# A change to a kernel

A Trainium2 kernel in raw Bass. Each change is traced through the code before it is run; then its result is given, and at the end why.

## The inputs

From the reference program:

~~~python
kernel_name = 'mk_audio_tower_d1_tok_audfeat512_r4_81dd2d'
~~~

The reference program's inputs, by name, type and shape:

~~~text
x: float32 [32, 125, 24]
L0_tok_W: float32 [128, 120]
L0_tok_b: float32 [128]
L0_tok_gamma: float32 [128]
L0_tok_beta: float32 [128]
L0_attn_Wq: float32 [128, 128]
L0_attn_bq: float32 [128]
L0_attn_Wk: float32 [128, 128]
L0_attn_bk: float32 [128]
L0_attn_Wv: float32 [128, 128]
L0_attn_bv: float32 [128]
L0_attn_Wo: float32 [128, 128]
L0_attn_bo: float32 [128]
L0_ffn_gate_w: float32 [16, 128]
L0_ffn_re_w1: float32 [16, 128, 512]
L0_ffn_re_b1: float32 [16, 512]
L0_ffn_re_w2: float32 [16, 512, 128]
L0_ffn_re_b2: float32 [16, 128]
L0_ffn_se_w1: float32 [2, 128, 512]
L0_ffn_se_b1: float32 [2, 512]
L0_ffn_se_w2: float32 [2, 512, 128]
L0_ffn_se_b2: float32 [2, 128]
~~~

## The kernel

This version passes the check below. Parts that the changes do not touch are left out, as marked.

~~~python
from contextlib import ExitStack
import concourse.bass as bass
from concourse import mybir
P = 128
F32 = mybir.dt.float32
ALU = mybir.AluOpType
ACT = mybir.ActivationFunctionType
AX = mybir.AxisListType
COLUMNS = [("tok_b", 1), ("tok_gamma", 1), ("tok_beta", 1), ("bk", 2), ("b1", 8), ("bv", 1)]
WIDE = [("wk", 256), ("wqv", 256), ("wo", 128), ("gate", 16), ("ident", 128), ("head_of", 16),
        ("before", 128), ("every", 128), ("before_e", 256), ("bq", 128), ("numbers", 136), ("item_no", 128),
        ("spare_no", 136), ("difference", 128)]
# ... lines 13 to 23 left out
def build(nc, xT, tok_w, columns, wide, rows, re_w1, re_w2, se_w1, se_w2, re_b2, se_b2, re_b1, out):
    D, B, T = xT.shape
    CTX = tok_w.shape[0] // D
    S = T - CTX + 1
    C = tok_w.shape[1]
    H, DH = 8, 16
    HP = 2 * DH
    G = H * HP // P
    E, _, F = re_w1.shape
# ... lines 33 to 35 left out
    K = 4
    CB = 4
    NCH = B // CB
    QR = P // CB
    CW = CB * S
    N = B * S
    TS = P
# ... lines 43 to 53 left out
    with ExitStack() as ctx:
        def sb(name, shape):
            return ctx.enter_context(nc.sbuf_tensor(name, shape, F32))
        def sem(name):
            return ctx.enter_context(nc.semaphore(name))
# ... lines 59 to 65 left out
        xt_all = sb("xt_all", [P, B, S])
        store = sb("store", [P, B * C])
        hid_t = store[:, 0:B * S].rearrange("p (b s) -> p b s", b=B)
        x2_all = store[0:S, :].rearrange("p (b c) -> p b c", b=B)
        y_all = sb("y_all", [S, B, C])
# ... lines 71 to 74 left out
        st_all = sb("st_all", [S, B, 6])
        mean1 = sb("mean1", [S, B])
        mean2 = sb("mean2", [S, B])
        half_gap = sb("half_gap", [S, B])
        std1 = sb("std1", [S, B])
        rstd1 = sb("rstd1", [S, B])
        std2 = sb("std2", [S, B])
        rstd2 = sb("rstd2", [S, B])
        shift2 = sb("shift2", [S, B])
# ... lines 84 to 108 left out
        BE = B * E
        pick = w_flat[0:S, 0:K * BE].rearrange("s (k b e) -> s k b e", k=K, b=B)
        logits, left, hit = (w_flat[0:S, (K + n) * BE:(K + n + 1) * BE].rearrange("s (b e) -> s b e", b=B)
# ... lines 112 to 114 left out
        chosen = h_flat[0:S, 0:BE].rearrange("s (b e) -> s b e", b=B)
        counts, upto = (h_flat[0:S, n * BE:(n + 1) * BE].rearrange("s (e b) -> s e b", e=E) for n in (1, 2))
        top = sb("top", [S, B, 8])
        place = ctx.enter_context(nc.sbuf_tensor("place", [S, B, 8], mybir.dt.uint32))
        expert_k = sb("expert_k", [S, K, B])
# ... lines 120 to 122 left out
        gate_v = sb("gate_v", [S, K, B])
# ... lines 124 to 148 left out
        shared = x2_all
        back = w_flat[0:S, 0:8 * K * C].rearrange("s (n b k c) -> s n b k c", n=4, b=2, k=K)
        tokens = nc.dram_tensor("tokens", [N, C], F32, kind="Internal").ap()
        results = nc.dram_tensor("results", [1 + K * N + NT * TS, C], F32, kind="Internal").ap()
        ident = wide_sb[:, wide_at["ident"][0]:wide_at["ident"][1]]
        ident_s = ident[0:S, 0:S]
# ... lines 155 to 157 left out
        gate_w = wide_sb[:, wide_at["gate"][0]:wide_at["gate"][1]]
        head_of = wide_sb[:, wide_at["head_of"][0]:wide_at["head_of"][1]].rearrange("p (g h) -> p g h", g=G)
        before = wide_sb[0:S, wide_at["before"][0]:wide_at["before"][0] + S]
        every = wide_sb[0:S, wide_at["every"][0]:wide_at["every"][0] + S]
        before_e = wide_sb[0:S, wide_at["before_e"][0]:wide_at["before_e"][1]].rearrange("p (e f) -> p e f", e=E)
        numbers = wide_sb[:, wide_at["numbers"][0]:wide_at["numbers"][1]]
# ... lines 164 to 167 left out
        bo = rows_sb[0:1, row_at["bo"][0]:row_at["bo"][1]]
        ones = rows_sb[0:1, row_at["ones"][0]:row_at["ones"][0] + S]
        def column(name, n=0):
# ... lines 171 to 176 stand in the diff
        tokw_in = sem("tokw_in")
        params_in = sem("params_in")
        w_in = sem("w_in")
# ... lines 180 to 192 left out
        var1 = sem("var1")
        std1_ok = sem("std1_ok")
        rstd1_ok = sem("rstd1_ok")
        ln_step = sem("ln_step")
        ln_sum = sem("ln_sum")
        h2_kept = sem("h2_kept")
# ... lines 199 to 231 left out
        h2_mv = sem("h2_mv")
        var2 = sem("var2")
        std2_ok = sem("std2_ok")
        rstd2_ok = sem("rstd2_ok")
        x2_sb = sem("x2_sb")
        shift_ok = sem("shift_ok")
        x2_act = sem("x2_act")
        x2t_psum = sem("x2t_psum")
        x2t_sb = sem("x2t_sb")
        lg_psum = sem("lg_psum")
        lg_sb = sem("lg_sb")
        top_sb = sem("top_sb")
        place_sb = sem("place_sb")
        expert_sb = sem("expert_sb")
        pick_sb = sem("pick_sb")
# ... lines 247 to 249 left out
        gstep = sem("gstep")
        diff_sb = sem("diff_sb")
        g_diff = sem("g_diff")
# ... lines 253 to 260 left out
        chosen_ok = sem("chosen_ok")
# ... lines 262 to 281 left out
        part = sem("part")
# ... lines 283 to 288 left out
        def after(eng, s, n, most=B, per=1):
            n = count(n, most)
            if n is not None:
                eng.wait_ge(s, n * per if per != 1 else n)
# ... lines 293 to 336 left out
        def _(sp):
            steps = xT.rearrange("d b t -> d (b t)")
# ... lines 339 to 354 left out
            with sp.Fori(0, NCH) as c:
                sp.wait_ge(x2_sb, c * 2 + 2)
                sp.wait_ge(x2_act, c * 2 + 2)
                sp.dma_start(tokens.rearrange("(b s) c -> s b c", s=S)[:, bass.ts(c, CB), :],
                             x2_all[:, bass.ts(c, CB), :]).then_inc(tokens_out, 16)
# ... lines 360 to 374 left out
            with sp.Fori(0, NCH) as c:
                sp.wait_ge(y_done, c + 1)
                sp.dma_start(out.rearrange("b t c -> t b c")[:, bass.ts(c, CB), :],
                             y_all[:, bass.ts(c, CB), :]).then_inc(stored, 16)
            sp.wait_ge(stored, 16 * NCH)
        W_ALL = 16 * (E // 4 * (1 + FB) + 3)
        @block.gpsimd
        def _(pool):
# ... lines 383 to 389 left out
            def residual(b, p):
# ... lines 391 to 394 left out
                if lives(b - 5):
                    pool.wait_ge(h2_sb, b - 4)
                    nc.gpsimd.tensor_copy(y_all[:, b - 5, :], h2[:, 1 - p, :]).then_inc(h2_kept, 1)
# ... lines 398 to 400 left out
            for k in range(K):
                nc.gpsimd.tensor_tensor(pick[:, k, :, :], pick[:, k, :, :],
                                        gate_v[:, k, :].unsqueeze(2).broadcast_to([S, B, E]),
                                        ALU.mult).then_inc(weighed, 1)
            pool.wait_ge(weighed, 2)
            nc.gpsimd.tensor_tensor(comb[:, :, 0:E], pick[:, 0, :, :], pick[:, 1, :, :], ALU.add).then_inc(comb_ok, 1)
            for k in range(2, K):
                pool.wait_ge(weighed, k + 1)
                pool.wait_ge(comb_ok, k - 1)
                nc.gpsimd.tensor_tensor(comb[:, :, 0:E], comb[:, :, 0:E], pick[:, k, :, :],
                                        ALU.add).then_inc(comb_ok, 1)
            pool.wait_ge(tokens_out, 16 * NCH)
# ... lines 413 to 431 left out
        def _(pe):
            pe.wait_ge(tokw_in, 32)
            windows = frames.rearrange("p (b t) -> p b t", b=B)
            def tok_chunk(c, p):
                after(pe, tok_sb, c - 1, NCH)
                nc.tensor.matmul(ps[:, p, 0:CW], tokw_sb[:, :], windows[:, c * CB:(c + 1) * CB, 0:S],
                                 start=True, stop=True).then_inc(tok_psum, 1)
            for c in range(NCH):
                if c % (NCH // 2) == 0:
                    pe.wait_ge(frames_in[c // (NCH // 2)], 16 * CTX)
                tok_chunk(c, c % 2)
            pe.wait_ge(params_in, 32)
            for c in range(NCH):
                pe.wait_ge(yt_sb, c + 1)
                after(pe, y_sb, c - 1)
                for s in range(CB):
                    mm = nc.tensor.transpose(ps[0:S, 2 + c % 2, s * C:(s + 1) * C],
                                             yt[:, c % 2, s * S:(s + 1) * S], ident)
                mm.then_inc(y_psum, 1)
            nc.tensor.matmul(ps[0:1, M1, 0:C], column("bv"), wo, start=True, stop=False)
            nc.tensor.matmul(ps[0:1, M1, 0:C], ones[0:1, 0:1], bo, start=False, stop=True).then_inc(bo_psum, 1)
# ... lines 453 to 458 stand in the diff
                    for s, n, per in ((x_t_sb, x, 1), (k_sb, k, G), (q_t_sb, q, 1), (o_t_sb, o, 1)):
                        if n is not None:
                            after(pe, s, n, per=per)
# ... lines 462 to 465 left out
                def scores(half):
# ... lines 467 to 472 left out
                    for j in (2 * half, 2 * half + 1):
                        for g in range(G):
                            rows_j = slice(HP * j, HP * j + HP)
                            mm = nc.tensor.matmul(ps[0:S, j, g * S:(g + 1) * S], q_t[rows_j, (r + 1) % 2, g, :],
                                                  k_t[rows_j, (r + 1) % 4, g, :], start=True, stop=True)
                    mm.then_inc(s_psum, 1)
                def turn_prob(half):
# ... lines 480 to 485 left out
                    for n in range(4):
                        mm = nc.tensor.transpose(ps[0:S, 4 + half, n * S:(n + 1) * S],
                                                 prob[:, r % 2, half, n, :], ident_s)
                    mm.then_inc(p_t_psum, 1)
                def outputs(g):
# ... lines 491 to 495 left out
                    mm = nc.tensor.matmul(ps[:, 4 + g, 0:4 * S],
                                          v_pad[:, r, 4 * g:4 * g + 4, :].rearrange("s h d -> s (h d)"),
                                          probs[:, g, :, :], start=True, stop=True)
                    if g == G - 1:
                        mm.then_inc(pv_psum, 1)
                scores(0)
                if lives(i + 2):
                    b = i + 2
                    after(pe, k_sb, b + 1, per=G)
                    m1_free(*((None, None, None, b - 3) if steady else (b, b, b - 3, b - 3)))
                    nc.tensor.matmul(ps[0:S, M1, 0:2 * C], xlnt[:, r % 2, :], wqv,
                                     start=True, stop=True).then_inc(qv_psum, 1)
                    for g in range(G):
                        mm = nc.tensor.matmul(ps[0:S, M1, 2 * C:2 * C + H], k_t[:, (r + 2) % 4, g, :],
                                              head_of[:, g, :], start=(g == 0), stop=(g == G - 1))
                    mm.then_inc(ks_psum, 1)
                turn_prob(0)
                if lives(i + 3):
                    b = i + 3
                    pe.wait_ge(x_ln, b + 1)
                    m0_free(*((None, None, None, b - 4) if steady else (b, b, b - 1, b - 4)))
                    nc.tensor.transpose(ps[:, M0, 0:S], xln[:, (r + 3) % 2, :], ident_s).then_inc(x_t_psum, 1)
                scores(1)
                turn_prob(1)
                if lives(i - 1):
                    b = i - 1
                    pe.wait_ge(o_low, b + 1)
                    pe.wait_ge(o_high, b + 1)
                    m1_free(*((b + 4, b + 4, None, None) if steady else (b + 4, b + 4, b, b)))
# ... lines 525 to 530 stand in the diff
                    m0_free(*((None, None, None, None) if steady else (None, b, b - 1, b - 4)))
                    for g in range(G):
                        mm = nc.tensor.matmul(ps[:, M0, g * S:(g + 1) * S], wk[:, g, :], xlnt[:, (r + 3) % 2, :],
                                              start=True, stop=True)
                    mm.then_inc(k_psum, 1)
                outputs(0)
                if lives(i + 2):
                    b = i + 2
                    pe.wait_ge(q_scaled, b + 1)
                    m0_free(*((None, b + 2, None, None) if steady else (b + 2, b + 2, b, b - 3)))
                    for g in range(G):
                        mm = nc.tensor.transpose(ps[:, M0, g * S:(g + 1) * S],
                                                 qpad[:, r % 2, g * 4:(g + 1) * 4, :].rearrange("s h d -> s (h d)"),
                                                 ident_s)
                    mm.then_inc(q_t_psum, 1)
                if lives(i - 1):
                    b = i - 1
                    pe.wait_ge(o_sb, b + 1)
                    m0_free(*((None, None, None, None) if steady else (b + 5, b + 5, b + 3, b)))
# ... lines 550 to 555 stand in the diff
                    pe.wait_ge(o_t_sb, b + 1)
                    m1_free(*((None, None, None, None) if steady else (b + 4, b + 4, b + 1, b)))
                    nc.tensor.matmul(ps[0:S, M1, 0:C], o_t[:, (r + 3) % 2, :], wo,
                                     start=True, stop=True).then_inc(pr_psum, 1)
            slots(pe, slot)
            def up(c, e, fb):
                after(pe, f1_sb, c * (SH * FB) + (e * FB + fb - FB + 1), 10 ** 6)
                nc.tensor.matmul(ps[:, fb, 0:CW], w1_sb[:, e, fb * P:(fb + 1) * P],
                                 xt_all[:, bass.ts(c, CB), :], start=True, stop=True).then_inc(f1_psum, 1)
            def down(c, of):
                for s in of:
                    for e in range(SH):
# ... lines 568 to 571 left out
                        for fb in range(FB):
                            mm = nc.tensor.matmul(ps[0:S, 4, s * C:(s + 1) * C], act_t[:, e, fb, s * S:(s + 1) * S],
                                                  w2_sb[:, e, fb, :], start=(e == 0 and fb == 0),
                                                  stop=(e == SH - 1 and fb == FB - 1))
                if of[-1] == CB - 1:
                    mm.then_inc(f2_psum, 1)
            def chunk(c, between=None):
                for e in range(SH):
                    for fb in range(FB):
                        up(c, e, fb)
# ... lines 582 to 603 stand in the diff
                flat = chosen[:, :, :].rearrange("s b e -> s (b e)")
                nc.tensor.matmul(ps[0:S, 7, 0:B * E], every, flat, start=True, stop=True).then_inc(ranks_psum, 1)
                nc.tensor.matmul(ps[0:S, 6, 0:B * E], before, flat, start=True, stop=True).then_inc(ranks_psum, 1)
# ... lines 607 to 614 left out
            def item_step(n, p):
                pe.wait_ge(sign_sb, n + 1)
                pe.wait_ge(hot_sb, n + 1)
                start = isinstance(n, int) and n == 0
                stop = isinstance(n, int) and n == K * B - 1
# ... lines 620 to 627 left out
            def slot(i, r):
# ... lines 629 to 633 left out
                if has(i + 1):
# ... lines 635 to 640 left out
                    for fb in range(FB):
                        mm = nc.tensor.matmul(ps[:, 2 + q % 2, fb * TS:(fb + 1) * TS], w_t[:, q % 4, fb * P:(fb + 1) * P],
                                              xg_t[:, q % 4, :], start=True, stop=True)
                    mm.then_inc(up_psum, 1)
                if has(i):
                    pe.wait_ge(up_sb, i + 1)
                    after(pe, yg_sb, i - 1, NT)
                    for fb in range(FB):
                        at = F + FB + fb * C
                        mm = nc.tensor.matmul(ps[:, 4 + r % 2, 0:C], hg_t[:, r % 4, fb, :], w_t[:, r % 4, at:at + C],
                                              start=(fb == 0), stop=(fb == FB - 1))
                    mm.then_inc(down_psum, 1)
            slots_of_tiles(pe, slot)
            pe.wait_ge(yg_sb, NT)
            def turn_weights(m):
                pe.wait_ge(cb_sb, m + 1)
                after(pe, cbt_sb, m, 10 ** 6)
                for p in range(2):
                    mm = nc.tensor.transpose(ps[:, 5, p * S:(p + 1) * S],
                                             comb_b[:, p, :, :].rearrange("s b e -> s (b e)"), ident_s)
                mm.then_inc(cbt_psum, 1)
# ... lines 662 to 678 left out
        def _(act):
# ... lines 680 to 683 left out
            for c in range(NCH):
                act.wait_ge(tok_psum, c + 1)
                nc.scalar.activation(hid_t[:, c * CB:(c + 1) * CB, :].rearrange("p b s -> p (b s)"),
                                     ps[:, c % 2, 0:CW], ACT.Relu, bias=column("tok_b")).then_inc(tok_sb, 1)
            act.wait_ge(bn_var, 1)
            nc.scalar.activation(bn_t[:, 1:2], bn_t[:, 0:1], ACT.Sqrt).then_inc(bn_std, 1)
            act.wait_ge(bn_step, 5)
            for c in range(NCH + 1):
                if c < NCH:
                    after(act, y_psum, c - 1)
                    nc.scalar.activation(yt[:, c % 2, :], hid_t[:, c * CB:(c + 1) * CB, :].rearrange("p b s -> p (b s)"),
                                         ACT.Identity, scale=bn_t[:, 2:3], bias=bn_t[:, 3:4]).then_inc(yt_sb, 1)
                if c > 0:
                    act.wait_ge(y_psum, c)
                    nc.scalar.copy(y_all[:, (c - 1) * CB:c * CB, :].rearrange("s b c -> s (b c)"),
                                   ps[0:S, 3 - c % 2, 0:CB * C]).then_inc(y_sb, 1)
            act.wait_ge(var1, 1)
            nc.scalar.activation(std1[:, :], rstd1[:, :], ACT.Sqrt).then_inc(std1_ok, 1)
            act.wait_ge(params_in, 32)
            act.wait_ge(bo_psum, 1)
# ... lines 704 to 710 stand in the diff
                        act.wait_ge(s_sub, 2 * b + half + 1)
                        x = prob[:, (r + 1) % 2, half, :, :]
                        nc.scalar.activation(x, x, ACT.Exp).then_inc(s_exp, 1)
                def keep_prob_t(half):
                    b = i
                    if lives(b):
                        act.wait_ge(p_t_psum, 2 * b + half + 1)
                        after(act, pv_psum, b - 1)
                        nc.scalar.copy(prob_t[:, r % 2, half, :, :].rearrange("s n t -> s (n t)"),
                                       ps[0:S, 4 + half, 0:4 * S]).then_inc(p_t_sb, 1)
                keep_prob_t(0)
                if lives(i + 3):
# ... lines 723 to 725 left out
                    nc.scalar.copy(xlnt[:, (r + 3) % 2, :], ps[:, M0, 0:S]).then_inc(x_t_sb, 1)
                exp(0)
                keep_prob_t(1)
                if lives(i + 3):
# ... lines 730 to 732 left out
                    for g in range(G):
                        nc.scalar.activation(k_t[:, (r + 3) % 4, g, :], ps[:, M0, g * S:(g + 1) * S], ACT.Relu,
                                             bias=column("bk", g)).then_inc(k_sb, 1)
                if lives(i + 2):
                    b = i + 2
                    act.wait_ge(q_t_psum, b + 1)
                    after(act, o_t_psum, b - 2)
# ... lines 740 to 751 stand in the diff
                    after(act, o_psum, b - 1)
                    for j in LOW:
                        rows_j = slice(HP * j, HP * j + HP)
# ... lines 755 to 776 stand in the diff
            def exp_picked():
                act.wait_ge(g_diff, NCH + 1)
                nc.scalar.activation(gate_v[:, :, :], gate_v[:, :, :], ACT.Exp).then_inc(g_exp, 1)
            def mean(c):
                act.wait_ge(f2_psum, c + 1)
                nc.scalar.activation(shared[:, bass.ts(c, CB), :].rearrange("s b c -> s (b c)"),
                                     ps[0:S, 4, 0:CB * C], ACT.Copy, scale=1.0 / SH).then_inc(shared_sb, 1)
            def chunk(c):
# ... lines 785 to 788 left out
                mean(c)
            act.wait_ge(tokens_out, 16 * NCH)
# ... lines 791 to 793 left out
            mean(0)
            for n in range(FB):
                gelu(1, 0, n)
            def item_step(n, p):
                act.wait_ge(rows_ok, 1)
                after(act, items_psum, n - 3, K * B)
                nc.scalar.activation(row_sign[:, p, :], numbers[0:S, 0:TS], ACT.Sign,
                                     bias=row_bias[:, bass.ds(n, 1)]).then_inc(sign_sb, 1)
# ... lines 802 to 805 left out
            def slot(i, r):
                if has(i + 1):
# ... lines 808 to 810 left out
                    for fb in range(FB):
                        g = nc.scalar.activation(hg_t[:, q % 4, fb, :], ps[:, 2 + q % 2, fb * TS:(fb + 1) * TS], ACT.Gelu,
                                                 bias=w_t[:, q % 4, F + fb:F + fb + 1])
                    g.then_inc(up_sb, 1)
            slots_of_tiles(act, slot)
            def last_chunk(m):
                act.wait_ge(cbt_psum, m + 1)
                after(act, b2_psum, 2 * m, 10 ** 6)
                nc.scalar.copy(comb_t[:, :, :].rearrange("p n s -> p (n s)"), ps[:, 5, 0:2 * S]).then_inc(cbt_sb, 1)
                chunk(m + PRE)
            last_chunk(0)
            with act.Fori(1, NCH // 2) as m:
                last_chunk(m)
            for c in range(PRE + NCH // 2, NCH):
                chunk(c)
        @block.vector
        def _(dve):
            v = nc.vector
            dve.wait_ge(tokw_in, 32)
            for c in range(NCH):
# ... lines 831 to 833 left out
            dve.wait_ge(tok_stats, NCH)
# ... lines 835 to 837 left out
            v.tensor_scalar(bn_t[:, 0:1], bn_mv[:, 1:2], BN_EPS, None, ALU.add).then_inc(bn_var, 1)
            dve.wait_ge(bn_std, 1)
            v.reciprocal(bn_t[:, 2:3], bn_t[:, 1:2]).then_inc(bn_step, 1)
            dve.wait_ge(bn_step, 2)
            v.tensor_tensor(bn_t[:, 2:3], bn_t[:, 2:3], column("tok_gamma"), ALU.mult).then_inc(bn_step, 1)
            dve.wait_ge(bn_step, 3)
            v.scalar_tensor_tensor(bn_t[:, 3:4], bn_mv[:, 0:1], bn_t[:, 2:3], column("tok_beta"),
# ... lines 845 to 873 stand in the diff
                    scores = ps[0:S, 2 * half:2 * half + 2, 0:G * S].rearrange("s j (g t) -> s j g t", g=G)
                    return scores, smax[:, (r + 1) % 2, half, :].rearrange("s (j g) -> s j g", g=G)
                def find_max(half):
                    if scored:
                        dve.wait_ge(s_psum, 2 * (i + 1) + half + 1)
                        scores, top4 = row_max(half)
                        v.tensor_reduce(top4, scores, AX.X, ALU.max).then_inc(s_max, 1)
                def below_max(half):
                    if scored:
# ... lines 883 to 885 left out
                        v.tensor_tensor(x[:, half, :, :, :], scores,
                                        top4.unsqueeze(3).broadcast_to([S, 2, G, S]), ALU.subtract).then_inc(s_sub, 1)
                find_max(0)
                below_max(0)
                if summed:
# ... lines 891 to 893 left out
                    v.tensor_scalar(kden[:, r % 2, :], ps[0:S, M1, 2 * C:2 * C + H], ATT_EPS, None,
                                    ALU.add).then_inc(ks_read, 1)
                    after(dve, q_scaled, b - 1)
                    v.tensor_tensor(q_sb[:, r % 2, :, :].rearrange("s h d -> s (h d)"), ps[0:S, M1, 0:C], bq,
                                    ALU.add).then_inc(qv_sb, 1)
                    dve.wait_ge(ks_read, b + 1)
                    v.reciprocal(krec[:, r % 2, :], kden[:, r % 2, :]).then_inc(ks_rec, 1)
# ... lines 901 to 906 left out
                    v.scalar_tensor_tensor(qpad[:, r % 2, :, 0:DH], q_sb[:, r % 2, :, :], 0.0,
                                           krec[:, r % 2, :].unsqueeze(2).broadcast_to([S, H, DH]),
                                           ALU.max, ALU.mult).then_inc(q_scaled, 1)
                find_max(1)
                if normed:
# ... lines 912 to 914 left out
                    v.reciprocal(orec[:, (r + 3) % 2, :], o[:, :, DH]).then_inc(o_rec, 1)
                    dve.wait_ge(o_rec, b + 1)
                    after(dve, o_t_psum, b - 1)
# ... lines 918 to 923 stand in the diff
                    after(dve, x_t_psum, b - 1)
                    v.tensor_scalar(xln[:, r % 2, :], y_all[:, b, :], mean1[:, bass.ds(b, 1)],
                                    rstd1[:, bass.ds(b, 1)], ALU.subtract, ALU.mult).then_inc(x_ln, 1)
                if lives(i):
# ... lines 928 to 930 left out
                    for j in HIGH:
                        rows_j = slice(HP * j, HP * j + HP)
                        cp = v.tensor_copy(o_pad[rows_j, r % 2, :, :], ps[rows_j, 4:6, j * S:(j + 1) * S])
                    cp.then_inc(o_high, 1)
                if normed:
# ... lines 936 to 938 left out
                    after(dve, h2_kept, b - 1)
                    v.tensor_tensor(h2[:, (r + 3) % 2, :], ps[0:S, M1, 0:C], y_all[:, b, :],
                                    ALU.add).then_inc(h2_sb, 1)
                    dve.wait_ge(h2_sb, b + 1)
# ... lines 943 to 1010 stand in the diff
            then(v.reciprocal(zrec[:, :], zsum[:, :]))
            then(v.tensor_tensor(gate_v[:, :, :], gate_v[:, :, :], zrec[:, :].unsqueeze(1).broadcast_to(over_picked),
                                 ALU.mult))
            then(v.tensor_copy(first[:, :], gate_v[:, 0, :]))
            v.tensor_tensor(gate_v[:, :, :], gate_v[:, :, :], first[:, :].unsqueeze(1).broadcast_to(over_picked),
                            ALU.subtract).then_inc(g_diff, 1)
# ... lines 1017 to 1019 left out
            then(v.tensor_copy(counts[:, :, :], cnt))
            flat = counts[:, :, :].rearrange("s e b -> s (e b)")
            then(v.tensor_tensor_scan(upto[:, :, :].rearrange("s e b -> s (e b)"), flat, flat, 0.0, ALU.add, ALU.max))
            then(v.tensor_copy(total[:, 0:1], upto[:, 0, B - 1:B]))
            then(v.tensor_tensor(total[:, 1:E], upto[:, 1:E, B - 1], upto[:, 0:E - 1, B - 1], ALU.subtract))
            then(v.tensor_scalar(tiles_of[:, :], total[:, :], 1.0 / TS, (TS - 1) / (2.0 * TS), ALU.mult, ALU.add))
            then(v.tensor_scalar(tiles_of[:, :], tiles_of[:, :], MAGIC, None, ALU.add))
            then(v.tensor_scalar(tiles_of[:, :], tiles_of[:, :], MAGIC, None, ALU.subtract))
            then(v.tensor_tensor(tile_pairs[:, :, :], before_e, tiles_of[:, :].unsqueeze(1).broadcast_to([S, E, E]),
                                 ALU.mult))
            then(v.tensor_reduce(tile_at[:, :], tile_pairs[:, :, :], AX.X, ALU.add))
            then(v.tensor_tensor(tile_end[:, :], tile_at[:, :], tiles_of[:, :], ALU.add))
            then(v.tensor_scalar(slot_at[:, :], tile_at[:, :], float(TS), None, ALU.mult))
            then(v.tensor_tensor(slot_at[:, 1:E], slot_at[:, 1:E], upto[:, 0:E - 1, B - 1], ALU.subtract))
            then(v.tensor_tensor(upto[:, :, :], upto[:, :, :], rank_in, ALU.add))
            then(v.tensor_tensor(upto[:, :, :], upto[:, :, :],
                                 slot_at[:, :].unsqueeze(2).broadcast_to([S, E, B]), ALU.add))
            for k in range(K):
# ... lines 1038 to 1046 left out
            v.tensor_scalar(slot_row[:, :, :], slot_row[:, :, :], 0.5, None, ALU.add).then_inc(rows_ok, 1)
# ... lines 1048 to 1050 left out
            v.tensor_tensor(gate_v[:, :, :], gate_v[:, :, :], zrec[:, :].unsqueeze(1).broadcast_to(over_picked),
                            ALU.mult).then_inc(gates_ok, 1)
            tile_at_n = slot_tile[:, :, :].rearrange("s k b -> s (k b)")
            def item_step(n, p):
                after(dve, items_psum, n - 3, K * B)
                v.tensor_scalar(tile_hot[:, p, :], numbers[0:S, 0:NT], tile_at_n[:, bass.ds(n, 1)],
                                item_no[:, bass.ds(n, 1)], ALU.is_equal, ALU.mult).then_inc(hot_sb, 1)
            items(dve, item_step)
            dve.wait_ge(items_psum, K * B)
# ... lines 1060 to 1075 left out
            dve.wait_ge(comb_ok, K - 1)
# ... lines 1077 to 1092 left out
            def combine(b, r, half):
                for k in range(K):
                    ins = v.scalar_tensor_tensor(y_all[:, b, :], back[:, r, half, k, :], gate_v[:, k, bass.ds(b, 1)],
                                                 y_all[:, b, :], ALU.mult, ALU.add)
                    if k < K - 1:
                        ins.then_inc(part, 1)
                        dve.wait_ge(part, b * (K - 1) + (k + 1))
                    else:
                        ins.then_inc(routed_added, 1)
# ... lines 1102 to 1106 left out
            def part_of_tail(m, last):
# ... lines 1108 to 1114 left out
                for p in range(2):
                    dve.wait_ge(b2_psum, 2 * m + p + 1)
                    seqs = y_all[:, bass.ds(8 * m + CB * p, CB), :].rearrange("s b c -> s (b c)")
                    v.tensor_tensor(seqs, ps[0:S, 6 + p, 0:CB * C], seqs, ALU.add).then_inc(b2_added, 1)
                for p in range(2):
# ... lines 1120 to 1122 left out
                    v.tensor_tensor(y_all[:, seqs, :], y_all[:, seqs, :], shared[:, seqs, :],
                                    ALU.add).then_inc(y_done, 1)
# ... lines 1125 to 1129 left out
def kernel(**inputs):
# ... lines 1131 to 1135 left out
    H, DH = 8, 16
    C = a["L0_tok_W"].shape[0]
    E, _, F = a["L0_ffn_re_w1"].shape
    B, T, D = a["x"].shape
# ... lines 1140 to 1144 left out
    S, K = T - a["L0_tok_W"].shape[1] // D + 1, 4
# ... lines 1146 to 1178 left out
~~~

## The check

Each version is built for the chip and then run in the instruction-level simulator with its race detector on. The run must end, and the outputs must be finite and agree with the reference within bounds. A version can fail by a data race, a semaphore race, a deadlock, NaN or inf, wrong values, a read of memory that it has not written, or a refusal by the build. The simulator fills memory that was never written with NaN and refuses most reads of bytes that still belong to an earlier tile.

## Change 1, to the kernel above

~~~diff
--- before.py
+++ after.py
@@ -171,6 +171,7 @@
             at = col_at[name][0] + n
             return cols_sb[:, at:at + 1]
         ps = ctx.enter_context(nc.psum_tensor("ps", [P, 8, 512], F32))
+        PARTS = (slice(0, B - CB), slice(B - CB, B))
         M0, M1 = 6, 7
         LOW, HIGH = (0, 1, 2), (3,)
         frames_in = [sem("frames_in0"), sem("frames_in1")]
@@ -453,6 +454,21 @@
             pe.wait_ge(bo_sb, 1)
             nc.tensor.matmul(ps[0:S, M1, 0:C], ones, bo_v[:, :], start=True, stop=True).then_inc(bo_psum, 1)
             pe.wait_ge(bo_sb, 2)
+            def gate(c):
+                if c < NCH:
+                    pe.wait_ge(x2_sb, (c + 1) * 2)
+                    pe.wait_ge(x2_act, (c + 1) * 2)
+                    after(pe, x2t_sb, c - 1)
+                    for s in range(CB):
+                        mm = nc.tensor.transpose(ps[:, c % 2, s * S:(s + 1) * S], x2_all[:, c * CB + s, :], ident_s)
+                    mm.then_inc(x2t_psum, 1)
+                if c > 0:
+                    pe.wait_ge(x2t_sb, c)
+                    after(pe, lg_sb, c - 2)
+                    for s in range(CB):
+                        mm = nc.tensor.matmul(ps[0:S, 3 - c % 2, s * E:(s + 1) * E], xt_all[:, (c - 1) * CB + s, :],
+                                              gate_w, start=True, stop=True)
+                    mm.then_inc(lg_psum, 1)
             def slot(i, r):
                 steady = not isinstance(i, int)
                 def m0_free(x, k, q, o):
@@ -525,6 +541,8 @@
                     for g in range(G):
                         mm = nc.tensor.transpose(ps[0:S, M1, g * P:(g + 1) * P], o_pad[:, (r + 3) % 2, g, :], ident)
                     mm.then_inc(o_psum, 1)
+                if not steady and i == B:
+                    gate(0)
                 if lives(i + 3):
                     b = i + 3
                     pe.wait_ge(x_t_sb, b + 1)
@@ -550,6 +568,8 @@
                     nc.tensor.transpose(ps[:, M0, G * S:(G + 1) * S],
                                         onorm[:, (r + 3) % 2, :, :].rearrange("s h d -> s (h d)"),
                                         ident_s).then_inc(o_t_psum, 1)
+                if not steady and i == B:
+                    gate(1)
                 outputs(1)
                 if lives(i - 1):
                     b = i - 1
@@ -582,22 +602,8 @@
                 if between is not None:
                     between()
                 down(c, range(CB))
-            for c in range(NCH + 1):
-                if c < NCH:
-                    pe.wait_ge(x2_sb, (c + 1) * 2)
-                    pe.wait_ge(x2_act, (c + 1) * 2)
-                    after(pe, x2t_sb, c - 1)
-                    for s in range(CB):
-                        mm = nc.tensor.transpose(ps[:, 6 + c % 2, s * S:(s + 1) * S], x2_all[:, c * CB + s, :],
-                                                 ident_s)
-                    mm.then_inc(x2t_psum, 1)
-                if c > 0:
-                    pe.wait_ge(x2t_sb, c)
-                    after(pe, lg_sb, c - 2)
-                    for s in range(CB):
-                        mm = nc.tensor.matmul(ps[0:S, 5 - c % 2, s * E:(s + 1) * E], xt_all[:, (c - 1) * CB + s, :],
-                                              gate_w, start=True, stop=True)
-                    mm.then_inc(lg_psum, 1)
+            for c in range(2, NCH + 1):
+                gate(c)
             pe.wait_ge(lg_sb, NCH)
             def ranks():
                 pe.wait_ge(chosen_ok, NCH)
@@ -704,7 +710,21 @@
             nc.scalar.copy(bo_v[:, :], ps[0:1, M1, 0:C]).then_inc(bo_sb, 1)
             act.wait_ge(bo_psum, 2)
             nc.scalar.copy(bo_all[:, :], ps[0:S, M1, 0:C]).then_inc(bo_sb, 1)
+            def deviation(part):
+                act.wait_ge(var2, part + 1)
+                nc.scalar.activation(std2[:, PARTS[part]], rstd2[:, PARTS[part]], ACT.Sqrt).then_inc(std2_ok, 1)
+            def gate(c):
+                if c < NCH:
+                    act.wait_ge(shift_ok, 2 if c == NCH - 1 else 1)
+                    for b in range(c * CB + 2, (c + 1) * CB):
+                        nc.scalar.activation(x2_all[:, b, :], y_all[:, b, :], ACT.Identity, scale=rstd2[:, b:b + 1],
+                                             bias=shift2[:, b:b + 1]).then_inc(x2_act, 1)
+                if c > 0:
+                    act.wait_ge(x2t_psum, c)
+                    nc.scalar.copy(xt_all[:, (c - 1) * CB:c * CB, :].rearrange("p b s -> p (b s)"),
+                                   ps[:, 1 - c % 2, 0:CW]).then_inc(x2t_sb, 1)
             def slot(i, r):
+                last = isinstance(i, int) and i >= B - 1
                 def exp(half):
                     b = i + 1
                     if lives(b):
@@ -740,12 +760,18 @@
                     after(act, s_psum, 2 * b - 2, 2 * B)
                     nc.scalar.copy(q_t[:, r % 2, :, :].rearrange("p g s -> p (g s)"),
                                    ps[:, M0, 0:G * S]).then_inc(q_t_sb, 1)
+                if last and i == B:
+                    gate(0)
                 if lives(i - 1):
                     b = i - 1
                     act.wait_ge(o_t_psum, b + 1)
                     after(act, pr_psum, b - 1)
                     nc.scalar.copy(o_t[:, (r + 3) % 2, :], ps[:, M0, G * S:(G + 1) * S]).then_inc(o_t_sb, 1)
                 exp(1)
+                if last and i == B - 1:
+                    deviation(0)
+                if last and i == B:
+                    gate(1)
                 if lives(i):
                     b = i
                     act.wait_ge(pv_psum, b + 1)
@@ -755,22 +781,15 @@
                         cp = nc.scalar.copy(o_pad[rows_j, r % 2, :, :], ps[rows_j, 4:6, j * S:(j + 1) * S])
                     cp.then_inc(o_low, 1)
             slots(act, slot)
+            gate(2)
+            gate(3)
+            deviation(1)
+            for c in range(4, NCH + 1):
+                gate(c)
             def gelu(c, e, fb):
                 act.wait_ge(f1_psum, c * (SH * FB) + (e * FB + fb + 1))
                 nc.scalar.activation(act_t[:, e, fb, :], ps[:, fb, 0:CW], ACT.Gelu,
                                      bias=column("b1", e * FB + fb)).then_inc(f1_sb, 1)
-            act.wait_ge(var2, 1)
-            nc.scalar.activation(std2[:, :], rstd2[:, :], ACT.Sqrt).then_inc(std2_ok, 1)
-            act.wait_ge(shift_ok, 1)
-            for c in range(NCH + 1):
-                if c < NCH:
-                    for b in range(c * CB + 2, (c + 1) * CB):
-                        nc.scalar.activation(x2_all[:, b, :], y_all[:, b, :], ACT.Identity, scale=rstd2[:, b:b + 1],
-                                             bias=shift2[:, b:b + 1]).then_inc(x2_act, 1)
-                if c > 0:
-                    act.wait_ge(x2t_psum, c)
-                    nc.scalar.copy(xt_all[:, (c - 1) * CB:c * CB, :].rearrange("p b s -> p (b s)"),
-                                   ps[:, 7 - c % 2, 0:CW]).then_inc(x2t_sb, 1)
             act.wait_ge(g_diff, NCH)
             nc.scalar.activation(left[:, :, :], left[:, :, :], ACT.Exp).then_inc(g_exp, 1)
             nc.scalar.activation(gate_v[:, :, :], gate_v[:, :, :], ACT.Exp).then_inc(g_exp, 1)
@@ -845,29 +864,101 @@
                                    ALU.mult, ALU.subtract).then_inc(bn_step, 1)
             dve.wait_ge(bn_step, 4)
             v.tensor_scalar(bn_t[:, 3:4], bn_t[:, 3:4], -1.0, None, ALU.mult).then_inc(bn_step, 1)
-            def join_stats(mean, var, done, ready):
-                v.tensor_tensor(mean[:, :], st_all[:, :, 1], st_all[:, :, 4], ALU.add).then_inc(ln_step, 1)
-                v.tensor_tensor(half_gap[:, :], st_all[:, :, 1], st_all[:, :, 4], ALU.subtract).then_inc(ln_step, 1)
+            def join_stats(mean, var, of, done, ready):
+                v.tensor_tensor(mean[:, of], st_all[:, of, 1], st_all[:, of, 4], ALU.add).then_inc(ln_step, 1)
+                v.tensor_tensor(half_gap[:, of], st_all[:, of, 1], st_all[:, of, 4], ALU.subtract).then_inc(ln_step, 1)
                 dve.wait_ge(ln_step, done + 2)
-                v.tensor_scalar(mean[:, :], mean[:, :], 0.5, None, ALU.mult).then_inc(ln_step, 1)
-                v.scalar_tensor_tensor(half_gap[:, :], half_gap[:, :], 0.25 * C, half_gap[:, :],
+                v.tensor_scalar(mean[:, of], mean[:, of], 0.5, None, ALU.mult).then_inc(ln_step, 1)
+                v.scalar_tensor_tensor(half_gap[:, of], half_gap[:, of], 0.25 * C, half_gap[:, of],
                                        ALU.mult, ALU.mult).then_inc(ln_step, 1)
                 dve.wait_ge(ln_step, done + 4)
-                v.tensor_tensor(var[:, :], st_all[:, :, 2], st_all[:, :, 5], ALU.add).then_inc(ln_sum, 1)
+                v.tensor_tensor(var[:, of], st_all[:, of, 2], st_all[:, of, 5], ALU.add).then_inc(ln_sum, 1)
                 dve.wait_ge(ln_sum, done // 2 + 1)
-                v.tensor_tensor(var[:, :], var[:, :], half_gap[:, :], ALU.add).then_inc(ln_sum, 1)
+                v.tensor_tensor(var[:, of], var[:, of], half_gap[:, of], ALU.add).then_inc(ln_sum, 1)
                 dve.wait_ge(ln_sum, done // 2 + 2)
-                v.tensor_scalar(var[:, :], var[:, :], 1.0 / C, LN_EPS, ALU.mult, ALU.add).then_inc(ready, 1)
+                v.tensor_scalar(var[:, of], var[:, of], 1.0 / C, LN_EPS, ALU.mult, ALU.add).then_inc(ready, 1)
             for b in range(B):
                 dve.wait_ge(y_sb, b // CB + 1)
                 v.bn_stats(st_all[:, b, :], y_all[:, b, :]).then_inc(y_stats, 1)
             dve.wait_ge(y_stats, B)
-            join_stats(mean1, rstd1, 0, var1)
+            join_stats(mean1, rstd1, slice(0, B), 0, var1)
             dve.wait_ge(std1_ok, 1)
             v.reciprocal(rstd1[:, :], std1[:, :]).then_inc(rstd1_ok, 1)
             dve.wait_ge(rstd1_ok, 1)
             dve.wait_ge(pads_zero, 5)
+            steps = [0]
+            def then(ins):
+                steps[0] += 1
+                ins.then_inc(gstep, 1)
+                dve.wait_ge(gstep, steps[0])
+            def sequences(c):
+                return slice(c * CB, (c + 1) * CB)
+            v.scalar_tensor_tensor(shift2[:, :], mean2[:, :], -1.0, rstd2[:, :], ALU.mult, ALU.mult)\
+             .then_inc(shift_ok, 1)
+            def variance(part):
+                done = PARTS[part].stop
+                dve.wait_ge(h2_mv, done)
+                join_stats(mean2, rstd2, PARTS[part], 4 + 4 * part, var2)
+            def scale(part):
+                of = PARTS[part]
+                dve.wait_ge(std2_ok, part + 1)
+                v.reciprocal(rstd2[:, of], std2[:, of]).then_inc(rstd2_ok, 1)
+                dve.wait_ge(rstd2_ok, part + 1)
+                v.scalar_tensor_tensor(shift2[:, of], mean2[:, of], -1.0, rstd2[:, of], ALU.mult, ALU.mult)\
+                 .then_inc(shift_ok, 1)
+                dve.wait_ge(h2_kept, of.stop)
+            def gate(c):
+                x, lg, pk = c, c - 3, c - 4
+                def normalise(of):
+                    dve.wait_ge(shift_ok, 2 if x == NCH - 1 else 1)
+                    for b in of:
+                        v.tensor_scalar(x2_all[:, b, :], y_all[:, b, :], mean2[:, b:b + 1], rstd2[:, b:b + 1],
+                                        ALU.subtract, ALU.mult).then_inc(x2_sb, 1)
+                if 0 <= lg < NCH:
+                    dve.wait_ge(lg_psum, lg + 1)
+                    v.tensor_copy(logits[:, sequences(lg), :].rearrange("s b e -> s (b e)"),
+                                  ps[0:S, 2 + lg % 2, 0:CB * E]).then_inc(lg_sb, 1)
+                if 0 <= pk < NCH:
+                    dve.wait_ge(place_sb, CB * (pk + 1))
+                    v.tensor_copy(expert_k[:, :, sequences(pk)],
+                                  place[:, sequences(pk), 0:K].rearrange("s b k -> s k b")).then_inc(expert_sb, 1)
+                if x < NCH:
+                    normalise(range(x * CB, x * CB + 1))
+                if 0 <= lg < NCH:
+                    dve.wait_ge(lg_sb, lg + 1)
+                    for b in range(lg * CB, (lg + 1) * CB):
+                        v.max(out=top[:, b, :], in_=logits[:, b, :]).then_inc(top_sb, 1)
+                if 0 <= pk < NCH:
+                    dve.wait_ge(expert_sb, pk + 1)
+                    v.tensor_tensor(pick[:, :, sequences(pk), :],
+                                    expert_k[:, :, sequences(pk)].unsqueeze(3).broadcast_to([S, K, CB, E]),
+                                    numbers[0:S, 0:E].unsqueeze(1).unsqueeze(1).broadcast_to([S, K, CB, E]),
+                                    ALU.is_equal).then_inc(pick_sb, 1)
+                if x < NCH:
+                    normalise(range(x * CB + 1, x * CB + 2))
+                if 0 <= lg < NCH:
+                    for b in range(lg * CB, (lg + 1) * CB):
+                        dve.wait_ge(top_sb, b + 1)
+                        v.max_index(out=place[:, b, :], in_max=top[:, b, :], in_values=logits[:, b, :])\
+                         .then_inc(place_sb, 1)
+                if 0 <= pk < NCH:
+                    dve.wait_ge(pick_sb, pk + 1)
+                    v.tensor_reduce(chosen[:, sequences(pk), :],
+                                    pick[:, :, sequences(pk), :].rearrange("s k b e -> s b e k"),
+                                    AX.X, ALU.add).then_inc(chosen_ok, 1)
+                if 0 <= lg < NCH:
+                    v.tensor_tensor(left[:, sequences(lg), :], logits[:, sequences(lg), :],
+                                    top[:, sequences(lg), 0:1].broadcast_to([S, CB, E]), ALU.subtract)\
+                     .then_inc(diff_sb, 1)
+                    v.tensor_tensor(gate_v[:, :, sequences(lg)],
+                                    top[:, sequences(lg), 0:K].rearrange("s b k -> s k b"),
+                                    top[:, sequences(lg), 0:1].rearrange("s b k -> s k b")
+                                    .broadcast_to([S, K, CB]), ALU.subtract).then_inc(g_diff, 1)
             def slot(i, r):
+                last = isinstance(i, int) and i == B
+                if last:
+                    scale(0)
+                    gate(0)
                 scored, summed, normed = lives(i + 1), lives(i + 2), lives(i - 1)
                 x = prob[:, (r + 1) % 2, :, :, :].rearrange("s h (j g) t -> s h j g t", g=G)
                 def row_max(half):
@@ -918,6 +1009,8 @@
                     v.tensor_tensor(onorm[:, (r + 3) % 2, :, :], o[:, :, 0:DH],
                                     orec[:, (r + 3) % 2, :].unsqueeze(2).broadcast_to([S, H, DH]),
                                     ALU.mult).then_inc(o_sb, 1)
+                if last:
+                    gate(1)
                 below_max(1)
                 if lives(i + 4):
                     b = i + 4
@@ -943,68 +1036,16 @@
                     v.bn_stats(ln_st[:, (r + 3) % 2, :], h2[:, (r + 3) % 2, :]).then_inc(h2_st, 1)
                     dve.wait_ge(h2_st, b + 1)
                     v.tensor_copy(st_all[:, b, :], ln_st[:, (r + 3) % 2, :]).then_inc(h2_mv, 1)
+                if isinstance(i, int) and i == B - 2:
+                    variance(0)
             slots(dve, slot)
-            dve.wait_ge(h2_mv, B)
-            dve.wait_ge(h2_kept, B)
-            join_stats(mean2, rstd2, 4, var2)
-            dve.wait_ge(std2_ok, 1)
-            v.reciprocal(rstd2[:, :], std2[:, :]).then_inc(rstd2_ok, 1)
-            dve.wait_ge(rstd2_ok, 1)
-            steps = [0]
-            def then(ins):
-                steps[0] += 1
-                ins.then_inc(gstep, 1)
-                dve.wait_ge(gstep, steps[0])
-            def sequences(c):
-                return slice(c * CB, (c + 1) * CB)
-            v.scalar_tensor_tensor(shift2[:, :], mean2[:, :], -1.0, rstd2[:, :], ALU.mult, ALU.mult)\
-             .then_inc(shift_ok, 1)
-            for c in range(NCH + 4):
-                x, lg, pk = c, c - 3, c - 4
-                def normalise(of):
-                    for b in of:
-                        v.tensor_scalar(x2_all[:, b, :], y_all[:, b, :], mean2[:, b:b + 1], rstd2[:, b:b + 1],
-                                        ALU.subtract, ALU.mult).then_inc(x2_sb, 1)
-                if 0 <= lg < NCH:
-                    dve.wait_ge(lg_psum, lg + 1)
-                    v.tensor_copy(logits[:, sequences(lg), :].rearrange("s b e -> s (b e)"),
-                                  ps[0:S, 4 + lg % 2, 0:CB * E]).then_inc(lg_sb, 1)
-                if 0 <= pk < NCH:
-                    dve.wait_ge(place_sb, CB * (pk + 1))
-                    v.tensor_copy(expert_k[:, :, sequences(pk)],
-                                  place[:, sequences(pk), 0:K].rearrange("s b k -> s k b")).then_inc(expert_sb, 1)
-                if x < NCH:
-                    normalise(range(x * CB, x * CB + 1))
-                if 0 <= lg < NCH:
-                    dve.wait_ge(lg_sb, lg + 1)
-                    for b in range(lg * CB, (lg + 1) * CB):
-                        v.max(out=top[:, b, :], in_=logits[:, b, :]).then_inc(top_sb, 1)
-                if 0 <= pk < NCH:
-                    dve.wait_ge(expert_sb, pk + 1)
-                    v.tensor_tensor(pick[:, :, sequences(pk), :],
-                                    expert_k[:, :, sequences(pk)].unsqueeze(3).broadcast_to([S, K, CB, E]),
-                                    numbers[0:S, 0:E].unsqueeze(1).unsqueeze(1).broadcast_to([S, K, CB, E]),
-                                    ALU.is_equal).then_inc(pick_sb, 1)
-                if x < NCH:
-                    normalise(range(x * CB + 1, x * CB + 2))
-                if 0 <= lg < NCH:
-                    for b in range(lg * CB, (lg + 1) * CB):
-                        dve.wait_ge(top_sb, b + 1)
-                        v.max_index(out=place[:, b, :], in_max=top[:, b, :], in_values=logits[:, b, :])\
-                         .then_inc(place_sb, 1)
-                if 0 <= pk < NCH:
-                    dve.wait_ge(pick_sb, pk + 1)
-                    v.tensor_reduce(chosen[:, sequences(pk), :],
-                                    pick[:, :, sequences(pk), :].rearrange("s k b e -> s b e k"),
-                                    AX.X, ALU.add).then_inc(chosen_ok, 1)
-                if 0 <= lg < NCH:
-                    v.tensor_tensor(left[:, sequences(lg), :], logits[:, sequences(lg), :],
-                                    top[:, sequences(lg), 0:1].broadcast_to([S, CB, E]), ALU.subtract)\
-                     .then_inc(diff_sb, 1)
-                    v.tensor_tensor(gate_v[:, :, sequences(lg)],
-                                    top[:, sequences(lg), 0:K].rearrange("s b k -> s k b"),
-                                    top[:, sequences(lg), 0:1].rearrange("s b k -> s k b")
-                                    .broadcast_to([S, K, CB]), ALU.subtract).then_inc(g_diff, 1)
+            gate(2)
+            variance(1)
+            gate(3)
+            gate(4)
+            scale(1)
+            for c in range(5, NCH + 4):
+                gate(c)
             over_picked = [S, K, B]
             dve.wait_ge(g_exp, 2)
             then(v.tensor_reduce(zsum[:, :], left[:, :, :], AX.X, ALU.add))
~~~

### Trace

1. Inventory of the hunks, in the diff's order.
- Setup: adds `PARTS = (slice(0, B - CB), slice(B - CB, B))`.
- PE: defines `gate(c)`. It transposes `x2_all` into bank `c % 2` and puts logits in bank `3 - c % 2`. It uses `x2_sb`, `x2_act`, `x2t_sb`, `x2t_psum`, `lg_sb`, `lg_psum`.
- PE slot: `gate(0)` and `gate(1)` run at `i == B`. The old loop on banks 6/7 and 5/4 becomes `range(2, NCH + 1)`.
- ACT: adds `deviation(part)` on `var2`, `std2`, `std2_ok`, and `gate(c)` on `shift_ok`, `x2_act`, `x2t_psum`, `x2t_sb`. Calls stand in slots B-1 and B and after the slots. The old Sqrt and loop are removed.
- DVE: `join_stats` gains `of`. `then`, `sequences` and a whole-width write of `shift2` move ahead of the slots. `variance`, `scale` and `gate` are added. Slot B calls `scale(0)`, `gate(0)`, `gate(1)`, and the end of slot B-2 calls `variance(0)`. The tail is rewritten.

2. Sizes. `item_no` has 128 columns and is indexed by n below K * B with K = 4, so B = 32. CB = 4 gives NCH = 8. `before_e` is 256 = E * E, so E = 16. `PARTS` are 0:28 and 28:32. Chunks 0 to 6 lie in part 0 and chunk 7 in part 1.

3. `join_stats` counts. The `mean1` call takes `done = 0`, leaving `ln_step` 4 and `ln_sum` 2. `variance(0)` takes `done = 4`: it waits for `ln_step` 6 and 8, and for `ln_sum` 3 and 4. `variance(1)` takes `done = 8`: it waits for 10 and 12, and for 5 and 6. Each join adds 4 and 2, so the counts agree. Inside `variance` the local `done` is only the `h2_mv` count.

4. Is `h2_mv` high enough at `variance(0)`? At the end of slot i = 30, `normed` has handled b = 29, so 30 increments are issued and the wait is for 28. No deadlock arises there. Slots 30 to 32 must be integer slots. The driver `slots` is left out, so that peeling cannot be confirmed from the print, though existing code also branches on `isinstance`.

5. The moved statement on DVE. After `dve.wait_ge(pads_zero, 5)` and before any slot stands `v.scalar_tensor_tensor(shift2[:, :], mean2[:, :], -1.0, rstd2[:, :], ALU.mult, ALU.mult)` with `.then_inc(shift_ok, 1)`. Who has written `mean2` and `rstd2` by then? Both are separate tensors, `sb("mean2", [S, B])` and `sb("rstd2", [S, B])`, not views of `store`. The writers of `mean2` are `join_stats(mean2, rstd2, PARTS[part], ...)`, first reached at the end of slot 30. The writers of `rstd2` are that same call and the reciprocal in `scale`, first reached in slot 32. The earlier join writes `mean1`, `rstd1` and `half_gap` only. Before the move the statement stood behind `join_stats(mean2, ...)` and the wait on `rstd2_ok`. Now it reads [S, 32] of both tensors before their first write. Some lines between are omitted, but none printed writes them, and the old order had no need of such a write. Both operands are unwritten memory, which the simulator fills with NaN.

6. The increments of `shift_ok`. The early statement gives 1, `scale(0)` gives 2 and `scale(1)` gives 3. ACT `gate(0)` runs `act.wait_ge(shift_ok, 2 if c == NCH - 1 else 1)`, and for c = 0 the threshold 1 is already met by the early statement. In slot 32, ACT has just issued `deviation(0)` in slot 31 and the `o_low` copy, so it reads `rstd2[:, 2:3]` and `shift2[:, 2:3]` for b = 2. DVE in slot 32 runs `scale(0)`, which writes `rstd2[:, 0:28]` and `shift2[:, 0:28]`. Nothing on ACT ahead of these reads waits for `rstd2_ok` or for the second increment, so this is a data race. It also skips the order through `dve.wait_ge(h2_kept, of.stop)` for `y_all`.

7. Chunk 7 likewise. The wait for `shift_ok` 2 is met by `scale(0)`, while columns 28:32 come from `scale(1)` at count 3. ACT `gate(7)` reads them for b = 30 and 31 without that order. DVE's own `normalise` of b = 28 and 29 reads, beside `y_all`, only `mean2` and `rstd2`; `rstd2` is covered there by the wait `rstd2_ok` 2 inside `scale(1)`, so that place holds.

8. PSUM banks of `gate`. Scores use banks 0 to 3, and sequence 31's are read by `below_max(0)` and `below_max(1)` in slot 30. PE `gate(0)` in slot 32 waits for `x2_sb` 2, which DVE issues in its own slot 32 after those reads, behind the `rstd2_ok` wait. In-order queue issue is not completion, but ACT's Exp waits on `s_sub`, and the later PE work depends on it through `p_t_sb` and `pv_psum`. Bank 0 is therefore free by then. Bank 1 in `gate(1)` closes by the same chain. Logits go to banks 2 and 3: `gate(1)` writes bank 3 - 1 = 2 and DVE reads `2 + lg % 2` = 2 for lg = 0. Next, c = 2 writes 3 and lg = 1 reads 3. ACT reads `1 - c % 2`: c = 1 gives 0, where PE c = 0 wrote. These match.

9. Deadlock search in slot 32. DVE runs `scale(0)` on `std2_ok` 1. ACT issues `deviation(0)` in slot 31 on `var2` 1, which DVE gives at the end of slot 30. DVE `gate(0)` and `gate(1)` have lg and pk negative, so they only normalise. PE `gate(0)` needs `x2_act` 2, and ACT `gate(0)` comes before its `o_t_psum` wait. PE `gate(1)` needs `x2_act` 4 from ACT `gate(1)`, which follows the `o_t` copy, and that copy needs the transpose that PE issued before its `gate(1)` and `pr_psum` 30, which PE gives in slot 30. No cycle appears.

10. Operand rules. The new slices are SBUF fp32, all starting at partition 0, and no GpSimd operand is added. PE outputs are 4 * S or 4 * E columns within one bank. Nothing in the hunk suggests a build refusal.

11. Weighing. Two faults follow from the early statement. The first on every schedule is the read of `mean2` and `rstd2` before any write, long before slot 32. The ACT race on `rstd2` and `shift2` comes about thirty slots later. The forecast is a failure as a read of never-written memory; a race report is the next most likely label.

Verdict before the run: it reads memory that it has not written, or goes out of bounds (chance of passing: 2 in 100).

### Result

The version read memory that it had not written, or went out of bounds.

~~~text
RuntimeError: Attempt to read data for sbuf tensor mean2 (id: 22) accessed memory that's uninitialized
~~~

## Trying a fix

Step 5 found this fault: the message's `mean2` is the first tensor operand of the early whole-width `shift2` statement, reached before `variance(0)`. Deleting that statement suffices, since `scale` covers both slices; it also removes the extra `shift_ok` count behind steps 6 and 7.

~~~diff
--- before.py
+++ after.py
@@ -894,6 +894,4 @@
             def sequences(c):
                 return slice(c * CB, (c + 1) * CB)
-            v.scalar_tensor_tensor(shift2[:, :], mean2[:, :], -1.0, rstd2[:, :], ALU.mult, ALU.mult)\
-             .then_inc(shift_ok, 1)
             def variance(part):
                 done = PARTS[part].stop
~~~

`shift_ok` now reaches 1 after part 0 and 2 after part 1, as both `gate` functions expect. `scale` signals before its `h2_kept` wait, but ACT `gate(7)` follows `x2t_psum` 6, hence DVE `gate(5)` and `h2_kept` 32, so `y_all` is ordered. The remaining risk is a hidden race or deadlock through a left-out line in slot 32; the printed waits show none, so passing is likely. Chance of passing: 90 in 100.

The patched version passed the check.

The run confirms that the early statement was the fault and that the waits, those in left-out lines included, suffice in the simulator; the patched version was not run on a chip. The patch cures the fault and gives up nothing of the change. The try's words "behind steps 6 and 7" grant step 7 a race that its own forecast refutes through `x2t_psum` 6. The left-out lines of slot 32, named there as a risk, held nothing that fails.

## Why change 1 failed

By the stated check, bytes never written may as a rule not be read. Before the change, `join_stats(mean2, rstd2, 4, var2)` and the wait on `rstd2_ok` stood ahead of this statement and protected its operands.

A chip could be harmed too, by the code. The stray values in `shift2` are overwritten by `scale`, but the extra increment lets the wait in ACT's `gate(0)` pass before `scale(0)` has written `rstd2` and `shift2`. ACT could then normalise sequences 2 and 3 with a variance or a stale shift (not run).

The trace in hindsight. The forecast before the run was right, and step 5 decided it.

One sentence of step 7 is false: "ACT `gate(7)` reads them for b = 30 and 31 without that order". ACT's `gate(6)` first waits for `x2t_psum` 6. PE's `gate(5)` gives that after `x2_sb` 12, which comes from DVE's `gate(5)`, issued behind `scale(1)` and its `rstd2_ok` 2 wait. The threshold is one short, yet this chain orders the read.

Step 6, the race in `gate(0)`, holds in the code, but the run stopped at the unwritten read and did not show it. The patched version lacks it, since its first `shift_ok` increment comes from `scale(0)`. The last sentence of step 6, on `y_all`, names no second race. `scale` gives `shift_ok` before its `h2_kept` wait in either version, and `y_all` for sequences 2 and 3 is ordered through `var2`: DVE gives it after slot 30, where `after(dve, h2_kept, b - 1)` stands for b = 29. Step 4 rested on the left-out `slots`; the passing run settles that doubt and, for the simulator, the deadlock search of step 9.

To carry over. When a computation is split into parts and moved around a loop, check whether an old whole-width statement is left behind or now runs too early: find the first writer of each operand it reads, and recount every wait on the semaphore it increments.
